# A change to a kernel

A Trainium2 kernel in raw Bass. Each change is traced through the code before it is run; then its result is given, and at the end why.

## The inputs

From the reference program:

~~~python
kernel_name = 'mk_gnn_resnorm_d1_gnn_r8_2c6a2f'
~~~

The reference program's inputs, by name, type and shape:

~~~text
x: float32 [6250, 128]
src: int32 [106250]
dst: int32 [106250]
edge_attr_128: float32 [106250, 128]
L0_gnn_W1_ni: float32 [128, 128]
L0_gnn_W1_nj: float32 [128, 128]
L0_gnn_W1_fij: float32 [128, 128]
L0_gnn_W1_node: float32 [128, 128]
L0_gnn_attn1: float32 [128]
L0_gnn_W2_ni: float32 [128, 128]
L0_gnn_W2_nj: float32 [128, 128]
L0_gnn_W2_fij: float32 [128, 128]
L0_gnn_W2_node: float32 [128, 128]
L0_gnn_attn2: float32 [128]
~~~

## The kernel

This version passes the check below. Parts that the changes do not touch are left out, as marked.

~~~python
import concourse.bass as bass
from concourse import mybir
from contextlib import ExitStack
N, E, D = 6250, 106250, 128
P = 128
TG = 4
GC = 8
GS = 4
WIN = 42
TC = TG * GC
W = TG * P
CH = -(-E // (TC * P))
NT = CH * TC
NG = CH * GC
NS = -(-(N + P) // W)
NP = NS * W
XB = 3
# ... lines 18 to 24 stand in the diff
FILL = {0: 1, 1: 2, 2: 5, 3: 3, 4: 2, 5: 1}
SORTED = "dst lies in [0, N], its padding at N"
EARLY = CH - 2
READY = EARLY * 2 * NB - LEAD
SPEC = 20
AT_END = 8
# ... lines 31 to 42 left out
ROWS_AT = [5, 7, 5, 6, 7, 6, 6, 7]
def first_row(turn, g):
    before = 0 if turn == 0 else ROWS_AT[GC - 1] + (turn - 1) * sum(ROWS_AT)
    at = before + (0 if turn == 0 else sum(ROWS_AT[0:g]))
    return at, max(0, min(ROWS_AT[g], P - at))
class Layer:
    def __init__(self, sem, gathered, n, edges_in, proj, table, h1_out):
        self.n = n
        self.edges_in, self.proj = edges_in, proj
        self.table, self.h1_out = table, h1_out
# ... lines 53 to 61 left out
        self.edges_summed = sem(f"edges_summed{n}")
        self.z_scaled = sem(f"z_scaled{n}")
        self.f_made = sem(f"f_made{n}")
        self.score_made = sem(f"score_made{n}")
        self.score_copied = sem(f"score_copied{n}")
        self.h1_made = sem(f"h1_made{n}")
# ... lines 68 to 80 left out
        self.rows_copied = sem(f"rows_copied{n}") if h1_out is not None else None
# ... lines 82 to 84 left out
        self.low = sem(f"low{n}") if h1_out is not None else None
# ... lines 86 to 88 left out
        self.out_made = sem(f"out_made{n}") if h1_out is None else None
        self.ni_copied = sem(f"ni_copied{n}") if h1_out is not None else None
        self.slab_stored = sem(f"slab_stored{n}")
        self.line_in = sem(f"line_in{n}") if h1_out is None else None
        self.rows_in = sem(f"rows_in{n}") if h1_out is None else None
        self.aided_in = sem(f"aided_in{n}") if h1_out is None else None
        self.proj_stored = sem(f"proj_stored{n}") if h1_out is not None else None
class Parts:
    def __init__(self, sem, name):
# ... lines 98 to 100 left out
        self.low = sem(f"{name}_low")
        self.stored = [sem(f"{name}_stored{q}") for q in range(4)]
class Steps:
    def __init__(self, eng, sem):
        self.eng, self.sem, self.base, self.k = eng, sem, 0, 0
    def __call__(self, ins):
        self.k += 1
        ins.then_inc(self.sem, 1)
# ... lines 109 to 113 left out
def slab_at(k):
    if isinstance(k, int) and k == 0:
        return 0, (2 * NB - LEAD) // 2
# ... lines 117 to 122 stand in the diff
def program(nc, eT, xT, xrows, idxC, idxR, idxE, dstT, dstC, dst8, ends, w_fij1, w_ni1, w_nj1, w_node1, attn1,
            w_fij2, w_ni2, w_nj2, w_node2, attn2, out):
    f32, bf16, i32 = mybir.dt.float32, mybir.dt.bfloat16, mybir.dt.int32
    ALU, ACT = mybir.AluOpType, mybir.ActivationFunctionType
    DVE_, SP_, ACT_ = mybir.EngineType.DVE, mybir.EngineType.SP, mybir.EngineType.Activation
    proj = [nc.dram_tensor(f"proj{n}", [NP, 3 * D], bf16, kind="Internal").ap() for n in (1, 2)]
    x_table = nc.dram_tensor("x_table", [NP, 2 * D], f32, kind="Internal").ap()
    h0_table = nc.dram_tensor("h0_table", [NP, 2 * D], f32, kind="Internal").ap()
    h1T = nc.dram_tensor("h1T", [NG, P, W], f32, kind="Internal").ap()
# ... lines 132 to 134 left out
    with ctx:
        def sb(name, shape, dt=f32):
            return ctx.enter_context(nc.sbuf_tensor(name, shape, dt))
        def pb(name):
            return ctx.enter_context(nc.psum_tensor(name, [P, W], f32))
        def sem(name):
            return ctx.enter_context(nc.semaphore(name))
        ident = sb("ident", [P, P])
# ... lines 143 to 148 left out
        zero_row = sb("zero_row", [1, P], bf16)
        wts = sb("wts", [P, 8, P])
        attn = sb("attn", [P, 2])
        attn_at = sb("attn_at", [P, 2, 2 * TC - 1])
        FIJ, NI, NJ, NODE = 0, 1, 2, 3
# ... lines 154 to 159 left out
        group_row = sb("group_row", [1, NG], i32)
# ... lines 161 to 167 left out
        edge_in = [sb(f"edge_in{g}", [P, W]) for g in range(GS)]
        window = [sb(f"window{g}", [P, 3 * TG, P], bf16) for g in range(GS // 2)]
        stage = sb("stage", [P, 2 * P])
        line = sb("line", [1, P], i32)
        rel_bc = [sb(f"rel_bc{g}", [P, W], bf16) for g in range(GS)]
        xsrc = [sb(f"xsrc{b}", [P, TC, 2 * P]) for b in range(XB)]
        node_of = sb("node_of", [P, 4], i32)
# ... lines 175 to 183 stand in the diff
        keep = sb("keep", [TC, P + 1])
        pen = sb("pen", [TC, P + 1])
        isF = sb("isF", [TC, P])
# ... lines 187 to 207 left out
        hs, xslab = hx[:, 0:TAIL], hx[:, TAIL:2 * TAIL]
# ... lines 209 to 213 left out
        part = [flat2[:, 8 * W + q * (3 * W // 2):8 * W + (q + 1) * (3 * W // 2)].bitcast(bf16)
# ... lines 215 to 223 left out
        xsT = [nrows[:, :, :].rearrange("p b d -> p (b d)"), hx[:, :]]
# ... lines 225 to 228 left out
        last_row = numT[0:1, 16 * P:16 * P + NT].bitcast(i32)
        whole = numT[0:1, 24 * P:24 * P + NT + 1]
        dst_col = numT[:, 32 * P:32 * P + NT].bitcast(i32)
        base_all = numT[:, 40 * P:40 * P + NT].bitcast(i32)
        stats = sb("stats", [P, 2, 6])
        mv = sb("mv", [P, 2, 2])
        std = sb("std", [P, 2])
        rstd = sb("rstd", [P, 2])
# ... lines 237 to 243 stand in the diff
        END_F, END_B = bSM[0:1, 128:128 + TC], bSM[0:1, 160:160 + TC]
        CD = bSM[0:TC, 192:194]
        SEND_F, SEND_B = bSM[0:1, 224:224 + TC], bSM[0:1, 256:256 + TC]
        SCD = bSM[0:TC, 288:290]
# ... lines 248 to 271 left out
        L1 = Layer(sem, gathered, 1, eT, proj[0], x_table[0:N, :], h1T)
# ... lines 273 to 282 left out
        block = ctx.enter_context(nc.Block())
# ... lines 284 to 287 left out
        rows4 = lambda t, m: t[bass.ds(m * W, W), :].rearrange("(b p) d -> p b d", p=P)
        slot_uses = [(NS + 3 - q) // 4 for q in range(4)]
        def slabs(eng, body):
            for m in range(4):
                body(m, m % 2, m, 0)
            turns = NS // 4 - 1
            with eng.Fori(0, turns) as j:
                for q in range(4):
# ... lines 296 to 301 stand in the diff
            return m - by, (q - by) % 2, (q - by) % 4, t if q >= by else t - 1
        def act_parts(act, made, parts, table, m, q, t, lag):
            if reached(m, lag) and not (isinstance(m, int) and m >= NS + lag):
                k, s, u, w = back(m, q, t, lag)
                act.wait_ge(made, k + 1)
                above(act, parts.stored[u], w * 16)
                nc.scalar.copy(part[u][:, :, 0, :], both[s][:, :, 1, :]).then_inc(parts.high, 1)
            if reached(m, lag + 1) and not (isinstance(m, int) and m >= NS + lag + 1):
                k, s, u, w = back(m, q, t, lag + 1)
                act.wait_ge(parts.rest, k + 1)
                nc.scalar.copy(part[u][:, :, 1, :], rest[s][:, :, :]).then_inc(parts.middle, 1)
            if reached(m, lag + 2):
                k, s, u, w = back(m, q, t, lag + 2)
                act.wait_ge(parts.low, k + 1)
                act.dma_start(rows4(table, k), part[u].rearrange("p b h d -> p b (h d)")
                              ).then_inc(parts.stored[u], 16)
        def dve_parts(dve, parts, m, q, t, lag):
# ... lines 319 to 324 left out
            if reached(m, lag + 1):
                k, s, u, w = back(m, q, t, lag + 1)
                dve.wait_ge(parts.middle, k + 1)
                nc.vector.tensor_tensor(part[u][:, :, 2, :], rest[s][:, :, :], part[u][:, :, 1, :], ALU.subtract
                                        ).then_inc(parts.low, 1)
        @block.sync
        def _(sp):
# ... lines 332 to 360 left out
            def slab_load(L, k):
                at, nb = slab_at(k)
# ... lines 363 to 372 left out
            def load_layer(L, narrow):
                def first_nodes(row, at, count, most):
                    _, first = nc.values_load_multi_w_load_instructions(
                        row[0:1, bass.ds(at, count)], engines=(SP_,), min_val=0, max_val=most,
                        skip_runtime_bounds_check_because=SORTED)
                    return first
# ... lines 379 to 418 left out
            def layer(L, narrow):
# ... lines 420 to 434 left out
                if L.n == 1:
# ... lines 436 to 443 left out
                    for part, at in zip(near_idx, (0, 2 * AT_END * P)):
                        count = min(2 * AT_END * P, SPEC * P - at)
# ... lines 446 to 476 left out
        def _(pool):
# ... lines 478 to 537 left out
            def gather_early():
# ... lines 539 to 542 left out
                for i in range(SPEC):
                    ready = READY if i < FAR else LATER
                    if i == FAR:
                        pool.wait_ge(L1.slab_stored, 16 * (EARLY + 1))
# ... lines 547 to 552 left out
            pool.wait_ge(L1.slab_stored, 16 * CH)
            layer(L2)
        @block.scalar
        def _(act):
            for k, w in enumerate(consts):
                act.dma_start(wts[:, k, :], w).then_inc(const_in, 16)
# ... lines 559 to 567 left out
                project(m, m % 2, m % 4, m // 4)
            for q in range(4):
                act.wait_ge(p_parts.stored[q], 16 * slot_uses[q])
# ... lines 571 to 586 stand in the diff
                    slab_rows(L, k)
                above(act, L.proj_stored, k * 16)
                nc.scalar.copy(nparts[0:nb, :, 0, :], products[:, :, 1, :]).then_inc(L.high, 1)
            def slab_middle(L, k):
                at, nb = slab_at(k)
                act.wait_ge(L.rest, k + 1)
                nc.scalar.copy(nparts[0:nb, :, 1, :], nj_rest(nb)).then_inc(L.middle, 1)
            def slab_std(L, k):
                at, nb = slab_at(k)
                act.wait_ge(L.var_made, k + 1)
                nc.scalar.activation(std[0:nb, :], std[0:nb, :], ACT.Sqrt).then_inc(L.std_made, 1)
            def slab_out(L, k):
                at, nb = slab_at(k)
                act.wait_ge(L.norm_made, k + 1)
                above(act, L.slab_stored, k * 16)
                for b in range(2):
                    last = nc.scalar.activation(nrows[0:nb, b, 0:P], bX2[0:nb, b * P:b * P + P], ACT.Identity,
                                                bias=shift[0:nb, b:b + 1], scale=rstd[0:nb, b:b + 1])
                last.then_inc(L.out_made, 1)
            def slab_rows(L, k):
                at, nb = slab_at(k)
                act.wait_ge(L.ni_copied, k + 1)
                act.dma_start(h0_table[bass.ds(at, 2 * nb), :].rearrange("(b p) d -> p b d", p=nb),
                              slab_tile(k)[0:nb, :, :]).then_inc(L.slab_stored, 16)
            def slab_store(L, k):
                at, nb = slab_at(k)
                rows = lambda t: t[bass.ds(at, 2 * nb), :].rearrange("(b p) d -> p b d", p=nb)
                if L.n == 2:
                    act.wait_ge(L.out_made, k + 1)
                    act.dma_start(rows(out), nrows[0:nb, :, 0:P]).then_inc(L.slab_stored, 16)
                    return
                if not (isinstance(k, int) and k >= EARLY - 1):
                    slab_rows(L, k)
                act.wait_ge(L.low, k + 1)
                act.dma_start(rows(proj[1]), nparts[0:nb, :, :, :].rearrange("p b h d -> p b (h d)")
                              ).then_inc(L.proj_stored, 16)
# ... lines 623 to 648 stand in the diff
                        copy_rows(n + 1, 1 - s)
                    if L.n == 2 and aid is not None:
                        aided_rows(*aid, c, g)
                def aided_rows(turn, u, begins, c, g):
                    if turn == 2 and g == GC - 3 and begins:
                        act.dma_start(line[:, :], idxR[bass.ds(u + 1, 1), :]).then_inc(L.line_in, 16)
                    if turn == 2 and g == GC - 2 and reached(u, 0):
                        act.wait_ge(L.rows_in, u * (16 * P) + 16 * P)
                        act.wait_ge(L.num_made, c * GC - GC)
                        act.dma_start(xsrc[AID_AT % XB][:, TC - 1, :], stage[:, :]).then_inc(L.aided_in, 16)
# ... lines 659 to 663 left out
                    at, count = first_row(turn, g)
                    if not begun or count == 0:
                        return
                    _, rows = nc.values_load_multi_w_load_instructions(
                        line[0:1, at:at + count], engines=(ACT_,), min_val=0, max_val=N - 1,
                        skip_runtime_bounds_check_because=IN_RANGE)
                    for p, row in enumerate(rows):
                        act.dma_start(stage[at + p:at + p + 1, :], L.table[bass.ds(row, 1), :]).then_inc(L.rows_in, 16)
                def gap(c, g):
                    n, s, q = c * GC + g, g % 2, g % GS
                    act.wait_ge(L.loaded[q], (c * (GC // GS) + g // GS + 1) * (48 if narrow else 96))
# ... lines 675 to 682 left out
                def copy_rows(n, s):
                    act.wait_ge(L.xt_made, n + 1)
                    above(act, L.z_made, n - 1)
                    nc.scalar.copy(xsT[s][:, :], bXT[:, :]).then_inc(L.xt_copied, 1)
                def turn(c, front, soft, aid=None):
                    for g in range(GC):
# ... lines 689 to 695 stand in the diff
                        slab_out(L, k)
                    slab_store(L, k)
                if L.n == 1:
# ... lines 699 to 702 left out
                if L.n == 2:
                    act.wait_ge(L1.slab_stored, 16 * CH)
# ... lines 705 to 742 left out
        def _(pe):
            mm, tp = nc.tensor.matmul, nc.tensor.transpose
            pe.wait_ge(const_made, 1)
            pe.wait_ge(const_in, 16 * 10)
            def project(m, s, q, t):
# ... lines 748 to 750 left out
                for b in range(TG):
                    last = mm(both[s][:, b, :, :], slab[q][:, b * P:b * P + P], wts[:, NI:NJ + 1, :],
                              start=True, stop=True)
                last.then_inc(p_made, 1)
            slabs(pe, project)
            def layer(L, narrow):
                ready = 48 if narrow else 96
                fij, ni = wts[:, (L.n - 1) * 4 + FIJ, :], wts[:, (L.n - 1) * 4 + NI, :]
                def transposed_rows(n):
                    b, g = n // GC, n % GC
                    pe.wait_ge(L.gathered[b][g], 16 * TG)
                    above(pe, L.xt_copied, n)
                    for i in range(TG):
                        last = tp(bXT[:, i * P:i * P + P], xsrc[b][:, g * TG + i, 0:P], ident[:, :])
                    last.then_inc(L.xt_made, 1)
# ... lines 766 to 777 stand in the diff
                        if b == (CH - 1) % XB and g == GC - 1:
                            short = SHORT * (L.n - 1 + (isinstance(c, int) and c == CH - 1))
                        if L.n == 2 and b == XB - 1 and g < SPEC // TG:
                            uses = rounds + L.uses_before[b]
                        if L.n == 2 and isinstance(c, int) and c == XB - 1 and g < SPEC // TG:
                            pe.wait_ge(fixed, (g + 1) * TG)
                        elif L.n == 2 and b == AID_AT % XB and g == GC - 1:
                            above(pe, L.aided_in, rounds * 16)
                            pe.sem_inc(pe_passed, 1)
                            earlier = (L.uses_before[b] + 1) * (16 * TG)
                            pe.wait_ge(L.gathered[b][g], rounds * (16 * (TG - 1)) + earlier)
# ... lines 789 to 818 stand in the diff
                        rows = xsrc[b][:, g * TG + i, 0:P]
                        if narrow:
                            last = mm(bAG[s][:, 0:WIN], rows, amat[s][:, i, 0:WIN],
                                      start=i == 0, stop=i == TG - 1)
                        else:
                            last = mm(bAG[s][:, i * P:i * P + P], rows, amat[s][:, i, :], start=True, stop=True)
                    last.then_inc(L.num_made, 1)
                def ends_to_row(k, step, f, b):
                    pe.wait_ge(L.soft_dve, k * 6 + step)
                    pe.sem_inc(pe_passed, 1)
                    tp(f, scanF[:, P - 1:P], ident[0:TC, 0:TC])
                    tp(b, scanB[:, 0:1], ident[0:TC, 0:TC]).then_inc(L.soft_pe, 1)
                def row_to_cols(k, step, cols, c_row, d_row):
                    pe.wait_ge(L.soft_dve, k * 6 + step)
                    pe.sem_inc(pe_passed, 1)
                    tp(cols[:, 0:1], c_row[0:1, 0:TC], ident[0:1, 0:1])
                    tp(cols[:, 1:2], d_row[0:1, 0:TC], ident[0:1, 0:1]).then_inc(L.soft_pe, 1)
                def weights_to_cols(k):
                    pe.wait_ge(L.soft_dve, k * 6 + 6)
                    pe.sem_inc(pe_passed, 1)
                    tp(ACOL, aexp[:, :], ident[0:TC, 0:TC])
                    tp(TCOL, seg[:, :], ident[0:TC, 0:TC])
                    mm(CCOL, ones[0:1, :], cfac[0:1, 0:1], start=True, stop=True).then_inc(L.soft_pe, 1)
# ... lines 842 to 875 stand in the diff
                        pe.wait_ge(L1.ni_copied, CH)
                        pe.wait_ge(L1.rows_copied, CH)
                        pe.wait_ge(L1.low, CH)
                    if j == 1:
                        pe.wait_ge(L1.h_made, CH)
                    if j >= 2:
                        pe.wait_ge(fixed, NEAR[j - 2][-1] + 1)
                    for u in NEAR[j]:
                        first = 0 if u < FAR else 2
                        for h in range(first, 4):
                            nb = slab_at(CH - 2 + h // 2)[1]
                            rows = (near_rows, nrows)[h // 2]
                            last = mm(near_bank[u], near[u][0:nb, h - first, :], rows[0:nb, h % 2, :],
                                      start=h == first, stop=h == 3)
                        last.then_inc(fix_made, 1)
                def keep_busy(count):
                    for _ in range(count):
# ... lines 893 to 898 stand in the diff
                            near_products(0)
                            near_products(1)
# ... lines 901 to 930 stand in the diff
                        if g in fill:
                            if g == 0:
                                pe.wait_ge(L.f_made if L.h1_out is None else L.h1_made, NG)
# ... lines 934 to 966 left out
        def _(dve):
# ... lines 968 to 1007 left out
            for h in range(4):
                at, nb = slab_at(CH - 2 + h // 2)
# ... lines 1010 to 1025 left out
            def layer(L, narrow):
                one = L.h1_out is not None
# ... lines 1028 to 1095 left out
                def rescale(base):
                    col = numT[:, bass.ds(base, 1)]
                    step(v.tensor_scalar(col, col, wcol[:, TC:TC + 1], None, ALU.mult))
                def weighted_onehot(n, g, draining):
                    s = g % 2
                    width = WIN if narrow else P
                    above(dve, L.num_made, n - 1)
                    if narrow and draining:
                        a, shape = amat[s][:, :, 0:WIN], (P, TG, WIN)
                        of = lambda cols: cols[:, g * TG:(g + 1) * TG].unsqueeze(2).broadcast_to(shape)
                        step(v.tensor_tensor(a, iota_row[:, 0:WIN].unsqueeze(1).broadcast_to(shape), of(relc),
                                             ALU.is_equal))
                        v.tensor_tensor(a, a, of(wcol), ALU.mult).then_inc(L.a_made, 1)
                        return
                    for i in range(TG):
                        t = g * TG + i
                        last = v.tensor_scalar(amat[s][:, i, 0:width], iota_row[:, 0:width], relc[:, t:t + 1],
                                               wcol[:, t:t + 1], ALU.is_equal, ALU.mult)
                    last.then_inc(L.a_made, 1)
                def add_sums(n, s, node=None):
                    nodes = [node] if narrow else first_nodes(base_row, n * TG, TG)
                    dve.wait_ge(L.num_made, n + 1)
                    for i, node in enumerate(nodes):
                        w = WIN if narrow else P
                        win = numT[:, bass.ds(node, w)]
                        ins = v.tensor_tensor(win, win, bAG[s][:, i * P:i * P + w], ALU.add)
                        if i < len(nodes) - 1:
                            step(ins)
                        else:
                            ins.then_inc(L.num_added, 1)
                            dve.wait_ge(L.num_added, n + 1)
                def first_nodes(row, at, count):
                    _, vals = nc.values_load_multi_w_load_instructions(
                        row[0:1, bass.ds(at, count)], engines=(DVE_,), min_val=0, max_val=N,
                        skip_runtime_bounds_check_because=SORTED)
                    return vals
                def one_hot(c, g):
                    n, s, q = c * GC + g, g % 2, g % GS
                    dve.wait_ge(L.loaded[q], (c * (GC // GS) + g // GS + 1) * ready)
                    above(dve, L.z_made, n - 1)
                    v.tensor_scalar(onehot[s][:, :], rel_bc[q][:, :], (iota_win if narrow else iota_col)[:, 0:1], None,
                                    ALU.is_equal).then_inc(L.onehot_made, 1)
                def slab_h(k):
                    at, nb = slab_at(k)
                    dve.wait_ge(L.slab_in, (k + 1) * 16)
# ... lines 1141 to 1150 stand in the diff
                    at, nb = slab_at(k)
                    if one:
                        above(dve, L.low, k)
                        dve.wait_ge(L.high, k + 1)
                        v.tensor_tensor(nj_rest(nb), nj_rest(nb), nparts[0:nb, :, 0, :], ALU.subtract
                                        ).then_inc(L.rest, 1)
                        return
                    dve.wait_ge(L.rows_made, k + 1)
                    for b in range(2):
                        last = v.bn_stats(stats[0:nb, b, :], bX2[0:nb, b * P:b * P + P])
                    step(last)
                    dve.sem_inc(dve_passed, 1)
                    for b in range(2):
                        last = v.bn_aggr(mv[0:nb, b, :], stats[0:nb, b, :])
                    step(last)
                    v.tensor_scalar(std[0:nb, :], mv[0:nb, :, 1], EPS, None, ALU.add).then_inc(L.var_made, 1)
                def slab_shift(k):
                    at, nb = slab_at(k)
# ... lines 1169 to 1173 left out
                def slab_low(k):
                    at, nb = slab_at(k)
# ... lines 1176 to 1178 left out
                def find_missing():
# ... lines 1180 to 1187 left out
                    for q in range(1, GS):
                        dve.wait_ge(L1.h1_stored[q], 16 * (NG // GS))
# ... lines 1190 to 1198 left out
                def fill_missing(j):
# ... lines 1200 to 1203 left out
                    for u in NEAR[j]:
                        v.copy_predicated(xsrc[XB - 1][:, u, :], missing[:, u:u + 1].broadcast_to((P, 2 * P)),
                                          near_bank[u]).then_inc(fixed, 1)
# ... lines 1207 to 1275 stand in the diff
                    slab_rest(k)
                    slab_low(k) if one else slab_shift(k)
                if L.n == 1:
# ... lines 1279 to 1284 left out
                v.memset(numT[:, :], 0.0).then_inc(num_zero, 1)
# ... lines 1286 to 1358 left out
~~~

## The check

Each version is built for the chip and then run in the instruction-level simulator with its race detector on. The run must end, and the outputs must be finite and agree with the reference within bounds. A version can fail by a data race, a semaphore race, a deadlock, NaN or inf, wrong values, a read of memory that it has not written, or a refusal by the build. The simulator fills memory that was never written with NaN and refuses most reads of bytes that still belong to an earlier tile. The race detector takes semaphore waits and drains, with what follows from them, as order. Queue order serves between TensorE's matmuls and transposes, except in the row-tile case below; on another engine it does not order a compute instruction's write after an earlier compute instruction's read, whatever the distance. It also counts as data races, when nothing orders them, two engines on one PSUM bank and 32-partition quadrant, reads included; two matmuls from different row tiles of one tiling mode into one bank and quadrant; and two Pool instructions in which different Q7 cores both read or both write the same 16 partitions, the cores being counted from each operand's start partition. A wait on an engine's compute instruction covers its earlier compute instructions. Most reads of SBUF or PSUM bytes last written under another tensor's name are refused, padding included.

## Change 1, to the kernel above

~~~diff
--- before.py
+++ after.py
@@ -18,7 +18,7 @@
 BIG = 1e38
 SLOPE = 0.2
 EPS = 1e-5
-LAG = GC + 5
+LAG = GC + 6
 NB = 121
 LEAD = 56
 TAIL = 256
@@ -117,6 +117,18 @@
     if isinstance(k, int) and k == CH - 1:
         return N - TAIL, TAIL // 2
     return k * (2 * NB) - LEAD, NB
+def bank_of(narrow, n, g):
+    if not narrow:
+        return g % 2
+    return (n - 2 * GC) % 3 if n >= 2 * GC else n % 2
+def apart(narrow, n):
+    return 3 if narrow and n >= 2 * GC + 3 else 2
+def later(c):
+    return 0 if isinstance(c, int) and c >= CH else 1
+def lags(c, g):
+    if not isinstance(c, int) or c < CH:
+        return [LAG]
+    return [LAG, LAG - 1] if (c, g) == (CH, 0) else [LAG - 1]
 def above(eng, sem, value):
     if not isinstance(value, int) or value > 0:
         eng.wait_ge(sem, value)
@@ -175,9 +187,9 @@
         missing = sb("missing", [P, SPEC], i32)
         idx_slot = [sb(f"idx_slot{b}", [P, TC], i32) for b in range(XB)]
         onehot = [sb(f"onehot{s}", [P, W], bf16) for s in range(2)]
-        zc = [sb(f"zc{s}", [P, W]) for s in range(2)]
+        zc = [sb(f"zc{s}", [P, W]) for s in range(3)]
         h1 = [sb(f"h1_{s}", [P, W]) for s in range(GS)]
-        fT = [sb(f"fT{s}", [P, W]) for s in range(2)]
+        fT = [sb(f"fT{s}", [P, W]) for s in range(3)]
         amat = [sb(f"amat{s}", [P, TG, P]) for s in range(2)]
         numT = sb("numT", [P, NP])
         score_sb = sb("score_sb", [TC, P])
@@ -237,7 +249,7 @@
         shift = sb("shift", [P, 2])
         bXT, bX2, bSC, bSM = pb("bXT"), pb("bX2"), pb("bSC"), pb("bSM")
         pair = [ctx.enter_context(nc.psum_tensor(f"pair{s}", [P, 2 * W], f32)) for s in range(2)]
-        bZ = [p[:, 0:W] for p in pair]
+        bZ = [p[:, 0:W] for p in pair] + [bXT[:, :]]
         bAG = [p[:, W:2 * W] for p in pair]
         both = [p[:, :].rearrange("p (b h d) -> p b h d", h=2, d=P) for p in pair]
         nj_rest = lambda nb: bX2[0:nb, :].rearrange("p (b h d) -> p b h d", h=2, d=P)[:, :, 1, :]
@@ -296,6 +308,10 @@
                     body(j * 4 + (4 + q), q % 2, q, j + 1)
             for m in range(4 + 4 * turns, NS):
                 body(m, m % 2, m % 4, m // 4)
+        def sum_bank(k, narrow):
+            return bX2 if narrow and k < CH - 2 else bXT
+        def rows_bank(L, k, narrow):
+            return bX2 if L.n == 2 or narrow and k < CH - 3 else bXT
         def reached(m, first):
             return not isinstance(m, int) or m >= first
         def back(m, q, t, by):
@@ -571,16 +587,19 @@
             act.dma_start(proj[1][N:NP, :], proj[0][N:NP, :]).then_inc(pad_copied, 16)
             def slab_tile(k):
                 return near_rows if isinstance(k, int) and k == CH - 2 else nrows
-            def slab_copies(L, k):
+            def slab_rows_copy(L, k, narrow):
                 at, nb = slab_at(k)
-                products = bX2[0:nb, :].rearrange("p (b h d) -> p b h d", h=2, d=P)
                 above(act, L.slab_stored, k * 16)
                 rows = slab_tile(k)
                 if isinstance(k, int) and k == CH - 2:
                     act.wait_ge(L.h1_stored[0], 16 * (NG // GS))
                 act.wait_ge(L.rows_made, k + 1)
-                nc.scalar.copy(rows[0:nb, :, 0:P], bXT[0:nb, 0:2 * P].rearrange("p (b d) -> p b d", d=P)
+                nc.scalar.copy(rows[0:nb, :, 0:P], rows_bank(L, k, narrow)[0:nb, 0:2 * P].rearrange("p (b d) -> p b d", d=P)
                                ).then_inc(L.rows_copied, 1)
+            def slab_products(L, k):
+                at, nb = slab_at(k)
+                products = bX2[0:nb, :].rearrange("p (b h d) -> p b h d", h=2, d=P)
+                rows = slab_tile(k)
                 act.wait_ge(L.proj_made, k + 1)
                 nc.scalar.copy(rows[0:nb, :, P:2 * P], products[:, :, 0, :]).then_inc(L.ni_copied, 1)
                 if isinstance(k, int) and k >= EARLY - 1:
@@ -623,26 +642,33 @@
             def layer(L, narrow):
                 def slot(c, g, front, soft, aid):
                     n, s = c * GC + g, g % 2
+                    z, d = bank_of(narrow, n, g), later(c)
                     ahead_made = L.n == 1 and front and not (isinstance(c, int) and n == NG - 1)
                     if ahead_made:
                         gap(c, g + 1)
                     if front:
                         act.wait_ge(L.z_made, n + 1)
-                        above(act, L.f_made, n - 1)
-                        nc.scalar.mul(zc[s][:, :], bZ[s][:, :], SLOPE).then_inc(L.z_scaled, 1)
+                        above(act, L.f_made, n - apart(narrow, n) + 1)
+                        nc.scalar.mul(zc[z][:, :], bZ[z][:, :], SLOPE).then_inc(L.z_scaled, 1)
                     if ahead_made:
                         one_hot(c, g + 1)
-                    if g == 0 and soft:
+                    if g == d and soft:
                         act.wait_ge(L.score_made, c * GC)
                         above(act, L.soft_dve, (c - 1) * 6 - 3)
                         nc.scalar.copy(score_sb[:, :], bSC[0:TC, 0:P]).then_inc(L.score_copied, 1)
-                    if g == 2 and soft:
+                    if g == 2 + d and soft:
                         act.wait_ge(L.soft_dve, (c - 1) * 6 + 3)
                         nc.scalar.activation(aexp[:, :], seg[:, :], ACT.Exp)
                         nc.scalar.activation(ecar[0:1, 1:2], ecar[0:1, 0:1], ACT.Exp).then_inc(L.soft_act, 1)
                     if narrow and not (isinstance(c, int) and c < 3):
-                        if L.n == 1 and g < 3:
-                            (slab_copies, slab_middle, slab_store)[g](L, c - 3)
+                        if L.n == 1 and g == d:
+                            slab_rows_copy(L, c - 3, narrow)
+                        if L.n == 1 and g == 3 * d:
+                            slab_products(L, c - 3)
+                        if L.n == 1 and g == 1 + 3 * d:
+                            slab_middle(L, c - 3)
+                        if L.n == 1 and g == 2 + 3 * d:
+                            slab_store(L, c - 3)
                         if L.n == 2 and g in (3, 5, 6):
                             {3: slab_std, 5: slab_out, 6: slab_store}[g](L, c - 3)
                     if L.n == 1 and isinstance(c, int) and n < 2 * GC - 1:
@@ -689,7 +715,8 @@
                         slot(c, g, front, soft, aid)
                 def whole_slab(k):
                     if L.n == 1:
-                        slab_copies(L, k)
+                        slab_rows_copy(L, k, narrow)
+                        slab_products(L, k)
                         slab_middle(L, k)
                     else:
                         slab_std(L, k)
@@ -766,12 +793,13 @@
                 def z_sum(c, g, b, rounds):
                     x_only = L.n == 1 and isinstance(c, int) and c < 2
                     n, s, q = c * GC + g, g % 2, g % GS
-                    above(pe, L.f_made if L.h1_out is None else L.h1_made, n - 1)
+                    z = bank_of(narrow, n, g)
+                    above(pe, L.f_made if L.h1_out is None else L.h1_made, n - apart(narrow, n) + 1)
                     pe.wait_ge(L.loaded[q], (c * (GC // GS) + g // GS + 1) * ready)
-                    mm(bZ[s][:, :], fij, edge_in[q][:, :], start=True, stop=False).then_inc(L.edges_summed, 1)
+                    mm(bZ[z][:, :], fij, edge_in[q][:, :], start=True, stop=False).then_inc(L.edges_summed, 1)
                     if x_only:
                         pe.wait_ge(L.xt_copied, n + 1)
-                        mm(bZ[s][:, :], ni, xsT[s][:, :], start=False, stop=False)
+                        mm(bZ[z][:, :], ni, xsT[s][:, :], start=False, stop=False)
                     else:
                         uses = rounds + (L.uses_before[b] + 1)
                         short = 0
@@ -789,30 +817,31 @@
                         else:
                             pe.wait_ge(L.gathered[b][g], uses * (16 * TG) - 16 * short)
                         for i in range(TG):
-                            mm(bZ[s][:, i * P:i * P + P], xsrc[b][:, g * TG + i, P:2 * P], ident[:, :],
+                            mm(bZ[z][:, i * P:i * P + P], xsrc[b][:, g * TG + i, P:2 * P], ident[:, :],
                                       start=False, stop=False, is_transpose=True, skip_group_check=True)
                     pe.wait_ge(L.onehot_made, n + 1)
                     if narrow:
-                        last = mm(bZ[s][:, :], window[q % 2][:, q // 2, :], onehot[s][:, :], start=False, stop=True)
+                        last = mm(bZ[z][:, :], window[q % 2][:, q // 2, :], onehot[s][:, :], start=False, stop=True)
                     else:
                         for i in range(TG):
                             for part in range(3):
-                                mm(bZ[s][:, i * P:i * P + P], window[q % 2][:, 3 * i + part, :],
+                                mm(bZ[z][:, i * P:i * P + P], window[q % 2][:, 3 * i + part, :],
                                    onehot[s][:, i * P:i * P + P], start=False, stop=False, skip_group_check=True)
-                        last = mm(bZ[s][:, :], zero_row[:, :], onehot[s][0:1, :], start=False, stop=True)
+                        last = mm(bZ[z][:, :], zero_row[:, :], onehot[s][0:1, :], start=False, stop=True)
                     last.then_inc(L.z_made, 1)
                 def scores(c, g):
-                    n, s = c * GC + g, g % 2
+                    n = c * GC + g
+                    z = bank_of(narrow, n, g)
                     pe.wait_ge(L.f_made, n + 1)
                     if g == 0:
                         above(pe, L.score_copied, c)
                     for i in range(TG):
                         t = g * TG + i
                         last = mm(bSC[0:TC, 0:P], attn_at[:, L.n - 1, TC - 1 - t:2 * TC - 1 - t],
-                                  fT[s][:, i * P:i * P + P], start=t == 0, stop=t == TC - 1)
+                                  fT[z][:, i * P:i * P + P], start=t == 0, stop=t == TC - 1)
                     last.then_inc(L.score_made, 1)
-                def partial(k, g, b):
-                    n, s = k * GC + g, g % 2
+                def partial(n, g, b):
+                    s = g % 2
                     pe.wait_ge(L.a_made, n + 1)
                     above(pe, L.num_added, n - 1)
                     for i in range(TG):
@@ -842,34 +871,46 @@
                 def slab_sum(k, added):
                     at, nb = slab_at(k)
                     pe.wait_ge(L.num_added, added)
-                    if L.n == 1:
+                    if narrow and k < CH - 2:
+                        above(pe, L.low if L.n == 1 else L.out_made, k)
+                        if L.n == 2 and k == 0:
+                            pe.wait_ge(L1.low, CH)
+                    elif L.n == 1:
                         above(pe, L.rows_copied, k)
                     else:
                         above(pe, L.h_made, k)
                         if isinstance(k, int) and k == 0:
                             pe.wait_ge(L1.rows_copied, CH)
-                    mm(bXT[:, 0:2 * nb], wts[:, (L.n - 1) * 4 + NODE, :], numT[:, bass.ds(at, 2 * nb)],
+                    mm(sum_bank(k, narrow)[:, 0:2 * nb], wts[:, (L.n - 1) * 4 + NODE, :], numT[:, bass.ds(at, 2 * nb)],
                        start=True, stop=True).then_inc(L.sum_made, 1)
-                def slab_rest(k):
+                block = lambda b, nb: hs[:, b * nb:b * nb + nb]
+                def slab_turned(k):
                     at, nb = slab_at(k)
-                    block = lambda b: hs[:, b * nb:b * nb + nb]
                     pe.wait_ge(L.h_made, k + 1)
                     if L.n == 2:
                         if isinstance(k, int) and k == 0:
                             pe.wait_ge(L1.low, CH)
                         above(pe, L.out_made, k)
                         for b in range(2):
-                            last = tp(bX2[0:nb, b * P:b * P + P], block(b), ident[:, :])
+                            last = tp(bX2[0:nb, b * P:b * P + P], block(b, nb), ident[:, :])
                         last.then_inc(L.rows_made, 1)
                         return
                     for b in range(2):
-                        last = tp(bXT[0:nb, b * P:b * P + P], block(b), ident[:, :])
+                        last = tp(rows_bank(L, k, narrow)[0:nb, b * P:b * P + P], block(b, nb), ident[:, :])
                     last.then_inc(L.rows_made, 1)
+                def slab_product(k):
+                    at, nb = slab_at(k)
+                    if narrow and k < CH - 3:
+                        pe.wait_ge(L.rows_copied, k + 1)
                     above(pe, L.low, k)
                     for b in range(2):
-                        last = mm(bX2[0:nb, 2 * b * P:2 * (b + 1) * P], block(b), wts[:, 4 + NI:4 + NJ + 1, :],
+                        last = mm(bX2[0:nb, 2 * b * P:2 * (b + 1) * P], block(b, nb), wts[:, 4 + NI:4 + NJ + 1, :],
                                   start=True, stop=True)
                     last.then_inc(L.proj_made, 1)
+                def slab_rest(k):
+                    slab_turned(k)
+                    if L.n == 1:
+                        slab_product(k)
                 def near_products(j):
                     pe.wait_ge(near_made, NEAR[j][-1] + 1)
                     if j == 0:
@@ -893,6 +934,7 @@
                         mm(bZ[0][:, 0:2 * P], ident[:, :], wts[:, 0:2, :], start=True, stop=True)
                 def turn(c, b, rounds, front, soft):
                     fill = FILL if isinstance(c, int) and c == CH else {}
+                    d = later(c)
                     for g in range(GC):
                         n = c * GC + g
                         if L.n == 2 and isinstance(c, int) and n == 0:
@@ -901,30 +943,38 @@
                         if front:
                             z_sum(c, g, b, rounds)
                         if soft:
-                            if g == 2:
+                            if g == 2 + d:
                                 row_to_cols(c - 1, 2, CD, rowC, rowD)
-                            if g == 3:
+                            if g == 3 + d:
                                 ends_to_row(c - 1, 4, SEND_F, SEND_B)
-                            if g == 4:
+                            if g == 4 + d:
                                 weights_to_cols(c - 1)
-                        if g == 0:
-                            if soft:
+                        if g < 2:
+                            if soft and g <= d:
+                                scores(c - 1, GC - 2 + g)
+                            if soft and d == 0 and g == 0:
                                 scores(c - 1, GC - 1)
                         elif front:
-                            scores(c, g - 1)
-                        if soft and g == 1:
+                            scores(c, g - 2)
+                        if soft and g == 1 + d:
                             ends_to_row(c - 1, 1, END_F, END_B)
                         if L.n == 1 and isinstance(c, int) and n < 2 * GC - 1:
                             transposed_rows(n + 1)
                         if narrow and not (isinstance(c, int) and not 2 <= c <= CH):
-                            if g == 6:
+                            if g == 6 + d:
                                 slab_sum(c - 2, (c - 1) * GC)
-                            if g == 7:
+                            if g == 7 and d == 0:
                                 slab_rest(c - 2)
-                        if not (isinstance(c, int) and not 0 <= n - LAG < NG):
-                            late = g < LAG - GC
-                            partial(c - 2 if late else c - 1, (g - LAG) % GC, (b - (2 if late else 1)) % XB)
-                        if soft and g == 3:
+                        if narrow and 3 <= c <= CH:
+                            if g == 0:
+                                slab_turned(c - 3)
+                            if g == 2 * d and L.n == 1:
+                                slab_product(c - 3)
+                        for lag in lags(c, g):
+                            if not (isinstance(c, int) and not 0 <= n - lag < NG):
+                                late = g < lag - GC
+                                partial(n - lag, (g - lag) % GC, (b - (2 if late else 1)) % XB)
+                        if soft and g == 3 + d:
                             row_to_cols(c - 1, 5, SCD, sumC, sumD)
                         if L.n == 2 and isinstance(c, int) and n > 0 and n in NEAR_AT:
                             near_products(NEAR_AT[n][0])
@@ -1141,10 +1191,10 @@
                     dve.wait_ge(L.sum_made, k + 1)
                     above(dve, L.proj_made if one else L.rows_made, k)
                     if one:
-                        ins = v.scalar_tensor_tensor(hs[:, 0:2 * nb], bXT[:, 0:2 * nb], 0.0, xslab[:, 0:2 * nb],
+                        ins = v.scalar_tensor_tensor(hs[:, 0:2 * nb], sum_bank(k, narrow)[:, 0:2 * nb], 0.0, xslab[:, 0:2 * nb],
                                                      ALU.max, ALU.add)
                     else:
-                        ins = v.scalar_tensor_tensor(hs[:, 0:2 * nb], xslab[:, 0:2 * nb], 2.0, bXT[:, 0:2 * nb],
+                        ins = v.scalar_tensor_tensor(hs[:, 0:2 * nb], xslab[:, 0:2 * nb], 2.0, sum_bank(k, narrow)[:, 0:2 * nb],
                                                      ALU.mult, ALU.add)
                     ins.then_inc(L.h_made, 1)
                 def slab_rest(k):
@@ -1207,69 +1257,70 @@
                 def turn(c, front, soft):
                     static = isinstance(c, int)
                     due = lambda n: not static or 0 <= n < NG
-                    begin = c * GC - LAG - 1
-                    if static and not due(begin):
-                        skip = min(GC, max(0, -begin))
-                    else:
-                        skip = 0
-                    count = min(GC - skip, NG - begin - skip) if static else GC
-                    nodes = [None] * GC
-                    if narrow and count > 0:
-                        nodes = [None] * skip + list(first_nodes(group_row, begin + skip, count)) + [None] * GC
-                    elif not narrow and due(c * GC - GC):
-                        nodes = [None] * (GC - 2) + list(first_nodes(group_row, c * GC - GC, 1)) + [None]
+                    d = later(c)
+                    nodes = {}
+                    if narrow:
+                        sums = [c * GC + g - lag - 1 for g in range(GC) for lag in lags(c, g)]
+                        sums = [m for m in sums if due(m)]
+                        if sums:
+                            nodes = dict(zip(sums, first_nodes(group_row, sums[0], len(sums))))
                     for g in range(GC):
-                        n, s, q = c * GC + g, g % 2, g % GS
+                        n, z, q = c * GC + g, bank_of(narrow, c * GC + g, g), g % GS
                         if not one and front and not (static and n == NG - 1):
                             one_hot(c, g + 1)
                         if not one and static and n > 0 and n in NEAR_AT:
                             for j in NEAR_AT[n]:
                                 make_near(j)
                         if soft:
-                            if g == 2:
+                            if g == 2 + d:
                                 subtract_maxima(c - 1)
-                            if g == 3:
+                            if g == 3 + d:
                                 dve.wait_ge(L.soft_dve, (c - 1) * 6 + 4)
                                 chain(c - 1, 4, SEND_F, SEND_B, ecar[0:1, 1:2], sumC, sumD, keepA, keepE, cont,
                                       ALU.mult, ALU.add, 0.0)
-                            if g == 4:
+                            if g == 4 + d:
                                 weight_cols(c - 1)
-                        if due(n - LAG - 1):
-                            add_sums(n - LAG - 1, (g - LAG - 1) % 2, nodes[g])
-                        if g == LAG - GC and due(c * GC - GC):
-                            rescale(nodes[GC - 2])
-                        if due(n - LAG + 1):
-                            weighted_onehot(n - LAG + 1, (g - LAG + 1) % GC, True)
+                        for lag in lags(c, g):
+                            if due(n - lag - 1):
+                                add_sums(n - lag - 1, (g - lag - 1) % 2, nodes[n - lag - 1] if narrow else None)
+                        if g == LAG - GC - 1 + d and due(c * GC - GC):
+                            if narrow:
+                                rescale(nodes[c * GC - GC])
+                            else:
+                                rescale(*first_nodes(group_row, c * GC - GC, 1))
+                        for lag in lags(c, g):
+                            if due(n - lag + 1):
+                                weighted_onehot(n - lag + 1, (g - lag + 1) % GC, True)
                         if front:
                             dve.wait_ge(L.z_scaled, n + 1)
-                            above(dve, L.score_made, n - 1)
-                            v.tensor_tensor(fT[s][:, :], bZ[s][:, :], zc[s][:, :], ALU.max).then_inc(L.f_made, 1)
+                            above(dve, L.score_made, n - apart(narrow, n) + 1)
+                            v.tensor_tensor(fT[z][:, :], bZ[z][:, :], zc[z][:, :], ALU.max).then_inc(L.f_made, 1)
                             if one:
                                 above(dve, L.h1_stored[q], (c * (GC // GS) + g // GS) * 16)
-                                v.scalar_tensor_tensor(h1[q][:, :], bZ[s][:, :], 0.0, edge_in[q][:, :],
+                                v.scalar_tensor_tensor(h1[q][:, :], bZ[z][:, :], 0.0, edge_in[q][:, :],
                                                        ALU.max, ALU.add).then_inc(L.h1_made, 1)
                         if not one and static and n - 1 in NEAR_AT:
                             for j in NEAR_AT[n - 1]:
                                 fill_missing(j)
                         if soft:
-                            if g == 0:
+                            if g == d:
                                 row_maxima(c - 1)
-                            if g == 1:
+                            if g == 1 + d:
                                 dve.wait_ge(L.soft_dve, (c - 1) * 6 + 1)
                                 chain(c - 1, 2, END_F, END_B, None, rowC, rowD, penA, penE, penC,
                                       ALU.add, ALU.max, -BIG)
-                            if g == 2:
+                            if g == 2 + d:
                                 row_sums(c - 1)
-                            if g == 3:
+                            if g == 3 + d:
                                 normalise(c - 1)
                         if front and g == 6:
                             masks(c)
                         if narrow:
-                            if g == 6 and not (static and not 2 <= c <= CH):
+                            if g == 6 + d and not (static and not 2 <= c <= CH):
                                 slab_h(c - 2)
-                            if g == 0 and not (static and c < 3):
+                            if g == (3 * d if one else d) and not (static and c < 3):
                                 slab_rest(c - 3)
-                            if g == (1 if one else 4) and not (static and c < 3):
+                            if g == (1 + 3 * d if one else 4) and not (static and c < 3):
                                 slab_low(c - 3) if one else slab_shift(c - 3)
                 def whole_slab(k):
                     slab_h(k)
~~~

### Trace

1. Hunks in order.
   - LAG goes 13 to 14. New helpers are `bank_of`, `apart`, `later` and `lags`.
   - `zc` and `fT` get three tiles each (4 KiB more per partition). `bZ` gets a third bank, bXT.
   - New `sum_bank` and `rows_bank` choose bX2 or bXT for slabs.
   - ACT: `slab_copies` is split, the z slot indices change, and the softmax and slab steps move by d.
   - PE: `z_sum`, `scores`, `partial`, `slab_sum`, `slab_turned` and `slab_product` change, and scores trail by two.
   - DVE: the `slab_h` bank, group nodes, lags and moved softmax and slab steps.

2. Constants: CH = 26, NG = 208, EARLY = 24. Narrow banks are n%2 for n < 16, then (n-16)%3: 16→0, 17→1, 18→bXT, 19→0, 207→191%3 = 2 = bXT. `apart` is 2 up to n = 18 and 3 from 19.

3. Is a Z bank overwritten too early? z_sum(16) waits for h1_made 15, which covers bank 0's group 14. z_sum(17) waits for 16, covering 15. z_sum(18) takes bXT; the last layer-1 row transpose there is 15, whose copy PE met through `xt_copied, n + 1` at z_sum(15). z_sum(19) waits for 17, covering 16. The same thresholds guard zc through f_made and fT through score_made. Layer 2 waits on f_made, and f is its only DVE reader of Z; f itself waits for z_scaled.

4. Can scores trailing by two deadlock against fT? In the wide form f(n) waits for score_made n-1, that is scores(n-2), which PE issues in slot n after z_sum(n), and z_sum(n) needs only f(n-2). At slots 0 and 1 PE issues scores(c-1,6) and (c-1,7). At c = 26, d = 0 and both go in slot 0. scores(c,0) at slot 2 waits for score_copied c, which ACT makes in slot 1 after score_made 8c. The chain advances.

5. Softmax, d = 1: row_maxima in 1, ends_to_row and chain in 2, row_to_cols, subtract, Exp and row_sums in 3, second ends, chain and normalise in 4, weights in 5. Each PE step waits for a DVE step from the previous slot's end, or, for `row_to_cols(c - 1, 5, ...)`, from the chain early in slot 4. That chain needs the PE `ends_to_row` issued earlier in slot 4. No cycle appears.

6. Do the weights match the chunk? weighted_onehot handles n-13: slot 8c+4 gives 8c-9, the last group of chunk c-2, and slot 8c+5 gives 8c-8 after weight_cols. Rescale runs at g = 6, after add_sums(8c-9), and the first new sum comes at g = 7. For c = 26 the lag is 13: onehot 200 at g = 4, weights at g = 4, sum 199 and rescale at g = 5. The order holds.

7. Double lag at n = 208. DVE does add 193, add 194, onehot 195, onehot 196. Add 194 needs partial(194), whose onehot came in slot 207 and whose num_added threshold is 193. PE's partial(195) needs a_made 196, issued after add 194, and num_added 194. Onehot 196 waits for num_made 195. All are met, and bank parities agree. Node keys at c = 26 are 193 to 201, contiguous nine, including 200 for rescale. At c = 1 the key is 0; at c = 27 they are 202 to 207.

8. Gathered rows: partial(n-14) uses b-2 while g < 6, which names chunk c-2. The 24-slot buffer period leaves ten slots. ACT's aided copy at g = 6 waits for num_made 8c-8, produced at PE slot g = 5. Pool's waits are left out.

9. Slab k < 23, layer 1: the sum in bX2 waits for low ≥ k, which covers the former product's readers (rest waits for high, and middle waits for rest; the body of `slab_low` is left out). slab_h reads it, then turned waits for h_made k+1 and writes bX2. ACT copies the rows, and product waits for rows_copied k+1 before overwriting. PE slots 7, 0 and 2 fit ACT slots 1, 3, 4 and 5 and DVE slots 7, 3 and 4. `hs` is rewritten only after proj_made k.

10. Slab 23: turned(23) at (26,0) writes bXT, where z(207) lived. Has h1(207) finished? The explicit `pe.wait_ge(... h1_made, NG)` comes later in the slot. But turned waits for h_made 24, and slab_h(23) follows h1(207) on DVE in slot (25,7); the wait covers earlier instructions. Closed by `pe.wait_ge(L.h_made, k + 1)`. Product 23 uses bX2, whose sum was read by slab_h(23). Sum 24 in bXT waits for rows_copied 24. Slabs 24 and 25 agree on bXT on all three engines.

11. Layer 2: sums below 24 and all turned rows use bX2, behind out_made k. slab_sum(c-2) at slot 7 waits for slab_out(c-3) at slot 5. For c = 26, sum 24 in bXT waits for h_made 24, covering f(207); turned(24) at slot 7 needs slab_out(23) at slot 5. The first sum also waits for L1.low CH.

12. Do near products still occupy bXT when layer 2 puts z(18) there? `near_products` waits for L1.rows_copied and L1.h_made, so bXT may be among `near_bank`. z_sum(18)'s first matmul precedes its `fixed` ≥ 12 wait; z_sum(17) has ensured only 8. Everything then depends on NEAR, NEAR_AT and `near_bank`, which are left out. If the last fill comes before slot 17, later DVE waits cover it. The printed lines establish no fault.

13. Dynamic k or n in narrow code would break `3 <= c <= CH`. The narrow driver is left out, and the helpers treat it as static; nothing printed passes a register there.

14. Legality and first writes: bXT is one 512-fp32 bank, so z matmuls fit the one-bank limit that the Trainium skill's PSUM page gives. A `start=True` matmul over the full bank clears its written bits. The zc[2] and fT[2] tiles are fully written before they are read. The SBUF total cannot be formed; 4 KiB is added.

15. The riskiest visible access is turned(23) over z(207) in bXT, closed by h_made 24. The near-product overlap at n = 18 remains unproved. The forecast is a pass, with residual risk of a data race there.

Verdict before the run: it passes the check (chance of passing: 70 in 100).

### Result

The version passed the check. It also gave the right result on a Trainium2 chip.

## Why change 1 passed

A near version failed with a data race:

~~~text
PsumBankConflict: PSUM bank conflict (core 0): DVE READ(pair1) and the earlier PE WRITE(pair1) both use PSUM bank 7, partitions 0-31, and nothing orders them: the earlier instruction is PE instruction #239 and engine DVE is only synchronized with PE instructions through #228.
Prior Instruction I-33309 :  PE Matmult out=[dt.float32@pair1_set+640:[[1024, 128], [1, 42]]] in=[dt.float32@amat1_set+384:[[512, 128], [1, 42]], dt.float32@xsrc0_set+1792:[[8192, 128], [1, 128]]] start_tensor_calc=False stop_tensor_calc=True tile_size=(128, 128) tile_position=(0, 0)  update:S[num_made1]++1
[cut]
~~~

From that version to this one (the hunks that bear on the fault; 15 others are left out):

~~~diff
--- before.py
+++ after.py
@@ -248,7 +250,6 @@
         bXT, bX2, bSC, bSM = pb("bXT"), pb("bX2"), pb("bSC"), pb("bSM")
         pair = [ctx.enter_context(nc.psum_tensor(f"pair{s}", [P, 2 * W], f32)) for s in range(2)]
-        bZ = [p[:, 0:W] for p in pair] + [pair[0][:, W:2 * W]]
-        wideAG = [p[:, W:2 * W] for p in pair]
-        narrowAG = [pair[1][:, W + s * P:W + s * P + WIN] for s in range(2)]
+        bZ = [p[:, 0:W] for p in pair] + [bXT[:, :]]
+        bAG = [p[:, W:2 * W] for p in pair]
         both = [p[:, :].rearrange("p (b h d) -> p b h d", h=2, d=P) for p in pair]
         nj_rest = lambda nb: bX2[0:nb, :].rearrange("p (b h d) -> p b h d", h=2, d=P)[:, :, 1, :]
@@ -833,8 +848,8 @@
                         rows = xsrc[b][:, g * TG + i, 0:P]
                         if narrow:
-                            last = mm(narrowAG[s], rows, amat[s][:, i, 0:WIN],
+                            last = mm(bAG[s][:, 0:WIN], rows, amat[s][:, i, 0:WIN],
                                       start=i == 0, stop=i == TG - 1)
                         else:
-                            last = mm(wideAG[s][:, i * P:i * P + P], rows, amat[s][:, i, :], start=True, stop=True)
+                            last = mm(bAG[s][:, i * P:i * P + P], rows, amat[s][:, i, :], start=True, stop=True)
                     last.then_inc(L.num_made, 1)
                 def ends_to_row(k, step, f, b):
@@ -1136,9 +1166,8 @@
                     nodes = [node] if narrow else first_nodes(base_row, n * TG, TG)
                     dve.wait_ge(L.num_made, n + 1)
-                    sums = narrowAG[s] if narrow else wideAG[s]
                     for i, node in enumerate(nodes):
                         w = WIN if narrow else P
                         win = numT[:, bass.ds(node, w)]
-                        ins = v.tensor_tensor(win, win, sums[:, i * P:i * P + w], ALU.add)
+                        ins = v.tensor_tensor(win, win, bAG[s][:, i * P:i * P + w], ALU.add)
                         if i < len(nodes) - 1:
                             step(ins)
~~~

The change needs a third Z bank. It could most easily have broken at that bank's home and at the sums' banks. Here `bZ` takes `bXT`, and `bAG = [p[:, W:2 * W] for p in pair]` keeps one bank per parity.

Besides `a_made`, `partial(n)` waits only for `above(pe, L.num_added, n - 1)`. It may therefore write sums n while DVE reads sums n-1, which have the other parity and so the other bank.

The near version gave `pair[0][:, W:2 * W]` to Z. It put both sums in `pair[1][:, W + s * P:W + s * P + WIN]`. Its PE write at `pair1_set+640` is W + P = 512 + 128, so s = 1. The DVE read is likely `add_sums` on slot 0, since the message does not print that instruction. The columns are disjoint but the bank is the same, and nothing orders the pair. The rule, stated by the check and by the Trainium skill's PSUM page, is bank and quadrant, not address.

Moving Z to `bXT` is safe from the narrow slabs because those below CH-2 sum in `bX2` and those below CH-3 turn there. The first turned slab back in `bXT`, 23, waits for `L.h_made` 24. DVE issues `slab_h(23)` after its reads of Z group 207.

The trace in hindsight. The forecast was right. Step 10 did most to decide it: slab 23's rows reuse `bXT` only after h_made 24. Steps 3 and 9 close the Z rotation and the `bX2` hand-over.

Step 12 is false in "If the last fill comes before slot 17, later DVE waits cover it". The third-bank `z_sum(18)` waits for f_made 17, that is f(16). In DVE slot 16 `fill_missing` follows f(16), so that wait covers only fills issued before f(16), in slot 15 or earlier.

Step 12's overlap doubt rested on left-out NEAR, NEAR_AT and `near_bank`; the pass shows no race there. Step 13 rested on the left-out driver, step 9 on the body of `slab_low`, and step 8 left out Pool's waits. Step 7 checked sum parity but never named the one-bank-per-parity need.

To carry over. When a rotation gains a PSUM bank, check every tenant of the borrowed bank and every double buffer squeezed to free one: a wait of n-1 between alternating slots needs the two slots in different banks or quadrants, not merely different columns.
